# A change to a kernel

A Trainium2 kernel in raw Bass. Each change is traced through the code before it is run; then its result is given, and at the end why.

## The inputs

From the reference program:

~~~python
kernel_name = 'mk_xattn_ffn_d2_seqx_r4_5a370c'
~~~

The reference program's inputs, by name, type and shape:

~~~text
x: float32 [32, 128, 256]
ctx_1024: float32 [32, 128, 256]
mask_BxS_bk1: bool [32, 128]
L0_ffn_w12: float32 [8, 1024, 256]
L0_ffn_w3: float32 [8, 256, 512]
L0_ffn_gate_w: float32 [8, 256]
L1_ffn_w1: float32 [1024, 256]
L1_ffn_b1: float32 [1024]
L1_ffn_w2: float32 [256, 1024]
L1_ffn_b2: float32 [256]
~~~

## The kernel

This version passes the check below. Parts that the changes do not touch are left out, as marked.

~~~python
from contextlib import ExitStack
import concourse.bass as bass
from concourse import mybir
ALU = mybir.AluOpType
ACT = mybir.ActivationFunctionType
DT = mybir.dt
F32, F32R, F16, BF16 = DT.float32, DT.float32r, DT.float16, DT.bfloat16
I32, U32, U8 = DT.int32, DT.uint32, DT.uint8
AX_X = mybir.AxisListType.X
P = 128
T = 32
D = 256
DC = D // P
E = 8
H = 512
HC = H // P
F = 1024
FC = F // P
Q = 4
NQ = T // Q
R = 2 * Q
NR = T // R
NB = 2 * T + E - 1
REGION = T * P + P
SPARE = E * REGION
Z_ROWS = SPARE + (E - 1) * P
ZP = 14
ZB = 4
READ = 8
# ... lines 30 to 41 left out
def after(eng, sem, count):
    if not (isinstance(count, int) and count <= 0):
        eng.wait_ge(sem, count)
# ... lines 45 to 50 left out
class Chain:
    def __init__(self, eng, sem, start):
        self.eng, self.sem, self.start, self.n = eng, sem, start, 0
    def post(self, ins):
        ins.then_inc(self.sem, 1)
        self.n += 1
    def join(self):
        self.eng.wait_ge(self.sem, self.start + self.n)
    def link(self, ins):
        self.post(ins)
        self.join()
def advance(sequence, n):
    for _ in range(n):
# ... lines 64 to 71 left out
    for _ in range(3):
# ... lines 73 to 76 left out
        chain.post(dve.scalar_tensor_tensor(out=u, in0=u, scalar=-0.5, in1=v, op0=ALU.mult, op1=ALU.mult))
        yield
        chain.join()
        chain.post(dve.scalar_tensor_tensor(out=y, in0=u, scalar=1.5, in1=y, op0=ALU.add, op1=ALU.mult))
# ... lines 81 to 93 left out
    chain.post(dve.scalar_tensor_tensor(out=var, in0=a, scalar=0.25, in1=var, op0=ALU.mult, op1=ALU.add))
# ... lines 95 to 97 left out
def at_tile(step, i, k, behind):
    shift, kk = divmod(k - behind, R)
# ... lines 100 to 102 left out
def build(nc, x, c_rows, c_turned, mask, w12, w3, gate, w1, b1, w2, b2, out):
    z_rows = nc.dram_tensor("z_rows", (Z_ROWS, 2 * D), F16, kind="Internal").ap()
    y_rows = nc.dram_tensor("expert_rows", (NB * P, D), F32, kind="Internal").ap()
    whole = ExitStack()
    with whole:
        def sbw(name, shape, dt):
            return whole.enter_context(nc.sbuf_tensor(name, shape, dt))
        def sem(name):
            return whole.enter_context(nc.semaphore(name))
        PS = whole.enter_context(nc.psum_tensor("banks", [P, 8, 512], F32))
        X1 = sbw("x_rows", [P, T, D], F32)
        ident = sbw("ident", [P, P], F32)
        ident16 = sbw("ident16", [P, P], F16)
        rowmask = sbw("rowmask", [P, T], F32)
        place = sbw("places_of_rows", [P, T, 2], U32)
        prob = sbw("prob", [P, 2, T], F32)
        moe = ExitStack()
        whole.enter_context(moe)
        def sbm(name, shape, dt):
            return moe.enter_context(nc.sbuf_tensor(name, shape, dt))
        W12 = sbm("w12_parts", [P, E, 2, DC, 2 * H], F16)
        W3H = sbm("w3_high", [P, E, HC, D], F32R)
        W3L = sbm("w3_low", [P, E, HC, D], F32R)
        blk_inv = sbm("blk_inv", [P, NB], F32)
        blk_exp = sbm("blk_exp", [P, NB], I32)
# ... lines 128 to 136 stand in the diff
    if e == E - 1:
        return w12_raw[:, :]
# ... lines 139 to 154 stand in the diff
        exp_e = sb("expert_id", [P, E + 1])
        exp_base = sb("region_row", [P, E + 1])
        put_at = sb("places_in_regions", [P, T, 2], U32)
# ... lines 158 to 192 stand in the diff
        c_in = [sem("c_in0"), sem("c_in1")]
        w12_in = [sem(f"w12_in{e}") for e in range(E)]
        w3_in0, w3_in = sem("w3_in0"), sem("w3_in")
        g_in, m_in = sem("gate_in"), sem("mask_in")
        ones_made, made, set_up = sem("ones_made"), sem("constants_made"), sem("set_up")
        x_stat, y_made, norms_made = sem("x_stat"), sem("y_made"), sem("norms_made")
        sc_made, sm_made, qp_made, x1_made, x1_stat = (sem(n) for n in (
            "scores_made", "scores_masked", "qproj_made", "x1_made", "x1_stat"))
        z_made, zh_made, zl_made, zt_made, zt_kept, lg_made = (sem(n) for n in (
            "z_made", "z_high_made", "z_low_made", "zt_made", "zt_kept", "logits_made"))
        picked, ranked, put, tables = sem("picked"), sem("ranked"), sem("places_put"), sem("block_tables")
        scattered = [sem(f"z_scattered{k}") for k in range(ZP)]
        zeros_made, tails = sem("zeros_made"), sem("tails_zeroed")
        gap, exped = sem("gap_ready"), sem("gap_exped")
        squared, totalled, scaled = sem("w12_squared"), sem("w12_totalled"), sem("w12_scaled")
        w_high, w3_high, w_low = sem("w12_high"), sem("w3_high"), sem("w_low")
        SCALE = 9
# ... lines 210 to 215 stand in the diff
        spans, col_x, col_z, batch_x, batch_z = [], {}, {}, {}, {}
        n = 0
        for b, (x0, x1, z0, z1) in enumerate(batches):
# ... lines 219 to 223 left out
            spans.append((lo, n))
# ... lines 225 to 228 left out
        ROUTES = ((0, 4), (4, 8), (8, 16), (16, 24), (24, 28), (28, 32))
        route_of = {t: r for r, (t0, t1) in enumerate(ROUTES) for t in range(t0, t1)}
        last_z = [z_step[t1 - 1] for t0, t1 in ROUTES]
        STEPS = last_z[-1] + 8
        SQUARE0 = 9
        def x_row(t):
            return X1[:, t, :]
        def raw12(e):
# ... lines 237 to 245 stand in the diff
                    after(sp, sc_made, 2 * h - 2)
                    u = h % 2
                    sp.dma_start(cT[:, 2 * u:2 * u + 2, :], ctd[:, 2 * h:2 * h + 2, :]).then_inc(c_in[u], 16)
                def load_w12(e):
                    sp.dma_start(raw12(e), w12[:, e, :]).then_inc(w12_in[e], 16)
                def load_w3(e):
                    sp.dma_start(W3L[:, e, :, :].bitcast(F32), w3[:, e, :, :]).then_inc(w3_in if e else w3_in0, 16)
                sp.dma_start(gT[:, :, :], gate).then_inc(g_in, 16)
                sp.dma_start(mf[:, :], mask).then_inc(m_in, 16)
                load_x(0)
                load_c(0)
                load_c(1)
                for g in range(1, 4):
                    load_x(g)
                for s in range(T):
                    if s % 2 == 0 and s // 2 + 2 < T // 2:
                        load_c(s // 2 + 2)
                    if s in (2, 3, 4, 5):
                        load_x(s + 2)
                    if 4 <= s < 4 + 2 * E:
                        (load_w3 if s % 2 else load_w12)(s // 2 - 2)
                sp.wait_ge(zeros_made, 1)
                sp.dma_start(z_rows[SPARE:, :].rearrange("(n p) d -> p n d", p=P),
                             zeros.unsqueeze(1).broadcast_to([P, E - 1, 2 * D])).then_inc(tails, 16)
                sp.wait_ge(tables, 2)
                _, tail = nc.values_load_multi_w_load_instructions(
                    tail_row[0:1, :], engines=(mybir.EngineType.SP,), min_val=0, max_val=SPARE - P,
# ... lines 273 to 284 stand in the diff
                pool.affine_select(out=tri[:, :], in_=ones[:, :], compare_op=ALU.is_ge, fill=0.0,
                                   base=0, pattern=[[1, P]], channel_multiplier=-1).then_inc(made, 1)
                pool.affine_select(out=ident[:, :], in_=ident[:, :], compare_op=ALU.not_equal, fill=1.0,
                                   base=0, pattern=[[-1, P]], channel_multiplier=1).then_inc(made, 1)
                pool.wait_ge(made, 2)
                pool.tensor_copy(ident16[:, :], ident[:, :]).then_inc(made, 1)
                pool.tensor_copy(ones16[:, :], ones[:, :]).then_inc(made, 1)
                pool.affine_select(out=lower16[:, :], in_=ones[:, :], compare_op=ALU.is_gt, fill=0.0,
                                   base=0, pattern=[[1, P]], channel_multiplier=-1).then_inc(made, 1)
                def iota(ap, pattern, base):
                    pool.iota(ap, pattern, base=base, channel_multiplier=0,
                              allow_small_or_imprecise_dtypes=True).then_inc(made, 1)
                iota(rev_e[:, :], [[-1, E]], E)
                iota(exp_e[:, :], [[1, E + 1]], 0)
                iota(exp_base[:, :], [[REGION, E + 1]], 0)
                iota(edge_t[:, :], [[P, T]], 0)
                iota(blk_j[:, :], [[1, NB]], 0)
                def scatter(t):
                    pool.wait_ge(put, PUT * (route_of[t] + 1))
                    pool.wait_ge(zl_made, t + 1)
                    for k in range(2):
# ... lines 306 to 316 stand in the diff
                    act.wait_ge(w12_in[e], 16)
                    cols = slice(half * 2 * H, (half + 1) * 2 * H)
                    a.activation(W3H[:, e, :, :].rearrange("p c d -> p (c d)").bitcast(BF16)[:, cols], raw12(e)[:, cols],
                                 ACT.Square, accum_out=ss[:, n:n + 1]).then_inc(squared, 1)
                def high_w12():
                    act.wait_ge(scaled, SCALE)
                    a.activation(part12(0, 0), raw12(0), ACT.Copy, scale=wsc[:, 0:1]).then_inc(w_high, 1)
                def make_y(t):
# ... lines 325 to 327 left out
                    a.activation(y[:, t % 2, :], x_row(t), ACT.Identity, scale=nsc[:, c:c + 1],
                                 bias=nbi[:, c:c + 1]).then_inc(y_made, 1)
                def make_z(t):
# ... lines 331 to 334 left out
                    a.activation(z[:, t % 2, :], x_row(t), ACT.Identity, scale=nsc[:, c:c + 1],
                                 bias=nbi[:, c:c + 1]).then_inc(z_made, 1)
                def high_z(t):
                    after(act, scattered[t % ZP], 32 * (t // ZP))
                    act.wait_ge(z_made, t + 1)
                    a.activation(zp[:, t % ZP, 0:D], z[:, t % 2, :], ACT.Copy).then_inc(zh_made, 1)
                def keep_zt(t):
                    after(act, lg_made, t - 1)
                    act.wait_ge(zt_made, t + 1)
                    a.activation(zT[:, t % 2, :], PS[:, 4 + t % 2, 0:D], ACT.Copy).then_inc(zt_kept, 1)
                for s in range(STEPS):
# ... lines 346 to 352 left out
                    if SQUARE0 <= s < SQUARE0 + 2 * E:
                        square(s - SQUARE0)
# ... lines 355 to 363 stand in the diff
                    bank = PS[:, t % 2, 0:P]
                    for c in range(DC):
                        chunk = cT[:, t % Q, c * P:(c + 1) * P]
                        pe.matmul(bank, chunk, chunk, start=(c == 0), stop=False)
                    pe.matmul(bank, ident16[:, :], ident16[:, :], start=False, stop=True).then_inc(sc_made, 1)
                def product(t):
                    after(pe, x1_made, t - 1)
                    pe.wait_ge(sm_made, t + 1)
                    pe.wait_ge(y_made, t + 1)
                    pe.matmul(PS[:, 2 + t % 2, 0:D], sm[:, t % 2, :], y[:, t % 2, :], start=True, stop=True)\
                        .then_inc(qp_made, 1)
                def turn_z(t):
                    after(pe, zt_kept, t - 1)
                    pe.wait_ge(z_made, t + 1)
                    for c in range(DC):
                        mm = pe.transpose(PS[:, 4 + t % 2, c * P:(c + 1) * P], z[:, t % 2, c * P:(c + 1) * P], ident[:, :])
                    mm.then_inc(zt_made, 1)
                def logits(t):
                    r = route_of[t]
                    t0 = ROUTES[r][0]
                    if t == t0 and r:
                        pe.wait_ge(picked, PICK * (r - 1) + 1)
                    pe.wait_ge(zt_kept, t + 1)
                    for c in range(DC):
                        mm = pe.matmul(PS[:, 6, (t - t0) * E:(t - t0 + 1) * E], zT[:, t % 2, c * P:(c + 1) * P],
                                       gT[:, c, :], start=(c == 0), stop=(c == DC - 1))
                    mm.then_inc(lg_made, 1)
                def rank(r):
                    t0, t1 = ROUTES[r]
                    tn = t1 + (t1 == T)
                    pe.wait_ge(picked, PICK * (r + 1))
# ... lines 395 to 398 left out
                    for t in range(tn - 1):
                        lo = max(t + 1, t0)
                        mm = pe.matmul(bank[:, (lo - t0) * E:], ones16[:, :],
                                       both[:, t:t + 1, :].broadcast_to([P, tn - lo, E]),
                                       start=False, stop=(t == tn - 2), skip_group_check=True)
                    mm.then_inc(ranked, 1)
                pe.wait_ge(made, 10)
                pe.wait_ge(set_up, SET_UP)
                for s in range(STEPS):
# ... lines 408 to 415 left out
                    if s == T + 2:
                        pe.wait_ge(sm_made, T)
                        pe.wait_ge(squared, 2 * E)
# ... lines 419 to 426 stand in the diff
                        dve.wait_ge(x_in[t // Q], 16)
                    v.bn_stats(stt[:, col_x[t], :], x_row(t)).then_inc(x_stat, 1)
                def mask_scores(t):
                    after(dve, qp_made, t - 1)
                    dve.wait_ge(sc_made, t + 1)
                    v.tensor_tensor(sm[:, t % 2, :], PS[:, t % 2, 0:P], tri[:, :], ALU.mult).then_inc(sm_made, 1)
                def add_product(t):
                    dve.wait_ge(qp_made, t + 1)
                    v.tensor_tensor(x_row(t), PS[:, 2 + t % 2, 0:D], x_row(t), ALU.add).then_inc(x1_made, 1)
                def x1_moments(t):
                    dve.wait_ge(x1_made, t + 1)
                    v.bn_stats(stt[:, col_z[t], :], x_row(t)).then_inc(x1_stat, 1)
# ... lines 439 to 511 left out
                def high_w3():
                    dve.wait_ge(w3_in0, 16)
                    dve.wait_ge(squared, 2)
                    v.tensor_copy(W3H[:, 0, :, :], W3L[:, 0, :, :].bitcast(F32)).then_inc(w3_high, 1)
                def low_w():
                    dve.wait_ge(w3_high, 1)
                    v.tensor_tensor(W3L[:, 0, :, :], W3L[:, 0, :, :].bitcast(F32), W3H[:, 0, :, :].bitcast(F32),
                                    ALU.subtract).then_inc(w_low, 1)
                    dve.wait_ge(w_high, 1)
                    v.scalar_tensor_tensor(out=part12(0, 1), in0=raw12(0), scalar=wsc[:, 0:1],
                                           in1=part12(0, 0), op0=ALU.mult, op1=ALU.subtract).then_inc(w_low, 1)
# ... lines 523 to 558 left out
                def put_down(r):
# ... lines 560 to 571 left out
                    assert ch.n == PUT
                def block_tables():
                    ch = Chain(dve, tables, 0)
                    last = T - ROUTES[-1][0]
                    ch.link(v.tensor_copy(n_e, PS[:, 7, last * E:(last + 1) * E]))
                    ch.post(v.tensor_tensor(tail_row[:, :], n_e, exp_base[:, 0:E], ALU.add))
                    ch.link(v.tensor_tensor(over, n_e.unsqueeze(2).broadcast_to([P, E, T]),
                                            edge_t[:, :].unsqueeze(1).broadcast_to([P, E, T]), ALU.is_gt))
                    ch.link(v.tensor_reduce(nblk, over, AX_X, ALU.add))
# ... lines 581 to 587 stand in the diff
                    ch.link(v.tensor_reduce(be, hot[:, :, 0:E], AX_X, ALU.add))
# ... lines 589 to 610 stand in the diff
                    if z1:
                        v.memset(unit[:, col_z[z0]:col_z[z1 - 1] + 1], 0.375 * Z_SCALE).then_inc(set_up, 1)
                dve.wait_ge(g_in, 16)
                v.tensor_scalar(gT[:, :, :], gT[:, :, :], 1.0 / Z_SCALE, None, ALU.mult).then_inc(set_up, 1)
                dve.wait_ge(m_in, 16)
                v.tensor_scalar(rowmask[:, :], mf[:, :], -NEG_BIG, NEG_BIG, ALU.mult, ALU.add).then_inc(set_up, 1)
# ... lines 617 to 622 left out
                for s in range(STEPS):
# ... lines 624 to 645 left out
                        x1_moments(s - 2)
                    advance(norm_links, NORM)
                    if s - 4 in last_z:
# ... lines 649 to 655 stand in the diff
                        scale()
                    if s == T + 4:
                        high_w3()
# ... lines 659 to 671 stand in the diff
        gl = sb("hidden_T_low", [P, 2, H], F32R)
        ye = sb("expert_out", [P, 2, D])
        z_in = [sem(f"z_turned{n}") for n in range(ZB)]
        ye_out = [sem("ye_out0"), sem("ye_out1")]
        h1_made, h2_made, s_made, g_made = (sem("moe_" + n) for n in ("h1", "h2", "silu", "hidden"))
        win_made = sem("moe_w12_of_block")
        gh_made, gl_made, y_made, ye_made = (sem("moe_" + n) for n in ("hidden_high", "hidden_low", "y", "ye"))
        w_ready, w_steps = sem("moe_experts_ready"), sem("moe_w_steps")
        def block_values(eng, table, j, most):
            _, found = nc.values_load_multi_w_load_instructions(
# ... lines 682 to 698 stand in the diff
                    load(j)
                    if j >= ZB - 1:
                        store(j - ZB + 1)
                for j in range(NB - ZB + 1, NB):
# ... lines 703 to 710 stand in the diff
                    high, low = (part_w12(W12, e, part) for part in range(2))
                    for n in range(4):
                        cols = slice(n * H, (n + 1) * H)
                        ch.link(pool.tensor_scalar(raw[:, cols], raw[:, cols], wsc[:, e:e + 1], None, ALU.mult))
                        ch.link(pool.tensor_copy(high[:, cols], raw[:, cols]))
                        ch.link(pool.tensor_tensor(low[:, cols], raw[:, cols], high[:, cols], ALU.subtract))
                    for c in range(HC):
                        ch.link(pool.tensor_copy(W3H[:, e, c, :], W3L[:, e, c, :].bitcast(F32)))
                        ch.link(pool.tensor_tensor(W3L[:, e, c, :], W3L[:, e, c, :].bitcast(F32),
# ... lines 720 to 730 stand in the diff
                        after(pe, s_made, j - 1)
                        after(pe, g_made, j - 1)
                        pe.wait_ge(z_in[j % ZB], 16 * (j // ZB) + 16)
                def up(j, u):
                    for half, made in ((0, h1_made), (1, h2_made)):
                        for hc in range(HC):
                            at = half * H + hc * P
                            n = 0
                            for c in range(DC):
# ... lines 740 to 746 stand in the diff
                def down(j, u, e):
                    pe.wait_ge(gl_made, j + 1)
                    after(pe, ye_made, j - 1)
                    n = 0
                    for c in range(HC):
                        for gg, w in ((gh, W3L), (gh, W3H), (gl, W3H)):
                            mm = pe.matmul(PS[:, 6 + u, 0:D], gg[:, u, c * P:(c + 1) * P],
                                           w[:, e, c, :].rearrange("p a d -> p (a d)"),
                                           start=(n == 0), stop=(n == 3 * HC - 1))
                            n += 1
# ... lines 757 to 762 stand in the diff
                for j in range(NB):
                    u = j % 2
                    if j % READ == 0:
                        e = [bass.ds(n, 1) for n in block_values(mybir.EngineType.PE, blk_exp, j, E - 1)]
# ... lines 767 to 774 stand in the diff
                    act.wait_ge(h1_made, j + 1)
                    a.activation(s[:, :], PS[:, 1 + 2 * u, :], ACT.Silu, scale=blk_inv[:, j:j + 1])\
                        .then_inc(s_made, 1)
                def round_g(j, u):
                    after(act, y_made, j - 1)
                    act.wait_ge(g_made, j + 1)
                    a.activation(gh[:, u, :], g[:, :], ACT.Copy).then_inc(gh_made, 1)
                def keep_y(j, u):
# ... lines 783 to 788 stand in the diff
                    u = j % 2
                    if j + 1 < NB:
                        silu(j + 1, 1 - u)
# ... lines 792 to 799 stand in the diff
                        e[:] = block_values(mybir.EngineType.DVE, blk_exp, j, E - 1)
                    dve.wait_ge(w_ready, (e[j % READ] & (E - 1)) + 1)
                    after(dve, h2_made, j - 1)
                    v.tensor_copy(win[:, u, :, :, :].rearrange("p a c h -> p (a c h)"),
                                  W12[:, bass.ds(e[j % READ], 1), :, :, :].rearrange("p b a c h -> p (b a c h)")).then_inc(win_made, 1)
                def hidden(j, u):
                    after(dve, gl_made, j)
                    dve.wait_ge(s_made, j + 1)
                    dve.wait_ge(h2_made, j + 1)
                    v.scalar_tensor_tensor(out=g[:, :], in0=PS[:, 2 + 2 * u, :], scalar=blk_inv[:, j:j + 1],
                                           in1=s[:, :], op0=ALU.mult, op1=ALU.mult).then_inc(g_made, 1)
                def rest_g(j, u):
                    after(dve, y_made, j - 1)
# ... lines 813 to 820 stand in the diff
                for j in range(NB):
                    u = j % 2
                    if j + 1 < NB:
                        hidden(j + 1, 1 - u)
                    if j + 3 < NB:
# ... lines 826 to 831 stand in the diff
        def sb(name, shape, dt=F32):
            return st.enter_context(nc.sbuf_tensor(name, shape, dt))
        w1q = sb("w1_ternary", [P, DC, F], F16)
        w2q = sb("w2_ternary", [P, FC, D], F16)
# ... lines 836 to 853 left out
        rows = sb("expert_rows_in", [P, R, 2, D])
# ... lines 855 to 862 left out
        stt = sb("moments1_in", [P, R, 6])
        mean, var, rst, tmp, qsc, qbi = (sb(n, [P, R]) for n in (
# ... lines 865 to 889 left out
        am, al, be, am2, k1, k2, ss = (sb("ffn_" + n, [P, R]) for n in (
            "amax", "alpha", "beta", "amax2", "k1", "k2", "squares"))
        a1, ar, ial, a2, r2, v2, tm2, ah = (sb("ffn_" + n, [P, Q]) for n in (
# ... lines 893 to 900 left out
        links2, t2_made, ht_made, ht_kept_act, ht_kept_dve, y_made, fin_made = (sem("f_" + n) for n in (
# ... lines 902 to 907 left out
        XT, BT, YS = 7, 6, (5, 0)
# ... lines 909 to 916 left out
        def at(i, k):
# ... lines 918 to 920 left out
        with nc.Block() as block:
            @block.sync
            def _(sp):
                def load(i, k):
                    after(sp, o_made, R * i + (k - (R - 1)))
                    sp.dma_start(cTs[:, k, :], ctd[:, at(i, k), :]).then_inc(c_in[k], 16)
                    sp.dma_start(cs[:, k, :], cd[:, at(i, k), :]).then_inc(c_in[k], 16)
                for k in range(R):
                    load(0, k)
                sp.dma_start(b1b[:, :], b1.partition_broadcast(P)).then_inc(b_in, 16)
                sp.dma_start(b2b[:, :], b2.partition_broadcast(P)).then_inc(b_in, 16)
                for n, w in enumerate((w1, w2)):
                    sp.dma_start(wst[:, n, :], w.rearrange("p c w -> p (c w)")).then_inc(w_in[n], 16)
                for i in range(1, NR):
                    for k in range(R):
                        load(i, k)
                for t in range(T):
                    sp.wait_ge(fin_made, t + 1)
                    sp.dma_start(od[:, t, :], fin[:, t % Q, :]).then_inc(o_out[t % Q], 16)
                sp.wait_ge(b_in, 32)
                for k in range(Q):
                    sp.wait_ge(o_out[k], 16 * NQ)
            @block.gpsimd
            def _(pool):
# ... lines 945 to 973 left out
                def add_b2(t):
# ... lines 975 to 977 left out
                    pool.tensor_tensor(xb[:, t % R, :], X1[:, t, :], b2b[:, :], ALU.add).then_inc(xb_made, 1)
# ... lines 979 to 991 left out
            def _(act):
# ... lines 993 to 1038 left out
                def keep_xt(t):
                    after(act, h_made, t - 1)
                    act.wait_ge(xt_made, t + 1)
                    a.activation(x1T[:, t % 2, :], PS[:, XT, 0:P].bitcast(F16), ACT.Identity, bias=magic[:, 2:3]).then_inc(xt_kept, 1)
# ... lines 1043 to 1076 left out
            def _(pe):
                def turn(i, k):
                    after(pe, qt_kept, R * i + (k - 1))
                    pe.wait_ge(q_made, R * i + (k + 1))
                    for c in range(DC):
                        mm = pe.transpose(PS[:, k % 2, c * P:(c + 1) * P], qs[:, k, c * P:(c + 1) * P], ident[:, :])
                    mm.then_inc(qt_made, 1)
                def scores(i, k):
# ... lines 1085 to 1087 left out
                    for c in range(DC):
                        mm = pe.matmul(PS[:, 2, 0:P], qT[:, k % 2, c * P:(c + 1) * P],
# ... lines 1090 to 1111 left out
                def mid_sums():
                    pe.wait_ge(w_sign, 2)
                    pe.wait_ge(mean_made, 2)
                    for c in range(FC):
                        mm = pe.matmul(PS[0:2, 6, 0:D], low_sel[:, :], w2q[:, c, :], start=(c == 0), stop=(c == FC - 1))
# ... lines 1117 to 1124 left out
                def turn_x(t):
                    after(pe, xt_kept, t)
                    pe.wait_ge(t1_made, t + 1)
                    for c in range(DC):
                        mm = pe.transpose(PS[:, XT, 0:P].bitcast(F16)[:, c * P:(c + 1) * P],
                                          low_half(t1[:, t % Q, c * P:(c + 1) * P]), ident16[:, :])
                    mm.then_inc(xt_made, 1)
                def turn_b(b):
                    pe.wait_ge(links1, L1 * (b + 1))
                    after(pe, bt_kept, b)
                    for n in range(Q):
                        mm = pe.transpose(PS[0:3, BT, n * P:(n + 1) * P], ial3[:, n, :].bitcast(F32), ident[:, :])
                    mm.then_inc(bt_made, 1)
                def up(t):
# ... lines 1139 to 1146 left out
                    for half in range(2):
                        mm = pe.matmul(PS[:, 1 + half, :], ialT[:, t // Q % 2, (t % Q) * P:(t % Q + 1) * P],
                                       b3[:, half * 512:(half + 1) * 512], start=False, stop=True)
                    mm.then_inc(h_made, 1)
                def turn_h(t):
                    wait_ht_kept(pe, t - 2)
                    pe.wait_ge(t2_made, t + 1)
                    for c in range(FC):
                        mm = pe.transpose(PS[:, 3 + t % 2, :].bitcast(F16)[:, c * P:(c + 1) * P],
                                          low_half(t2[:, t % 2, c * P:(c + 1) * P]), ident16[:, :])
                    mm.then_inc(ht_made, 1)
                def down(t):
# ... lines 1159 to 1162 left out
                    for c in range(FC):
                        mm = pe.matmul(bank, hT[:, t % 2, c * P:(c + 1) * P], w2q[:, c, :], start=False, stop=(c == FC - 1))
# ... lines 1165 to 1430 left out
def kernel(x, ctx_1024, mask_BxS_bk1, L0_ffn_w12, L0_ffn_w3, L0_ffn_gate_w, L1_ffn_w1, L1_ffn_b1, L1_ffn_w2, L1_ffn_b2):
# ... lines 1432 to 1436 left out
    w12, w3 = np.asarray(L0_ffn_w12), np.asarray(L0_ffn_w3)
# ... lines 1438 to 1451 left out
    for name, a in laid.items():
        a = np.ascontiguousarray(a)
        arrays[f"in_{name}"] = a
        args.append(nc.dram_tensor(f"in_{name}", a.shape, mybir.dt.from_np(a.dtype), kind="ExternalInput").ap())
# ... lines 1456 to 1459 left out
~~~

## The check

Each version is built for the chip and then run in the instruction-level simulator with its race detector on. The run must end, and the outputs must be finite and agree with the reference within bounds. A version can fail by a data race, a semaphore race, a deadlock, NaN or inf, wrong values, a read of memory that it has not written, or a refusal by the build. The simulator fills memory that was never written with NaN and refuses most reads of bytes that still belong to an earlier tile.

## Change 1, to the kernel above

~~~diff
--- before.py
+++ after.py
@@ -128,9 +128,8 @@
         blk_row = sbm("blk_row", [P, NB], I32)
         w12_raw = sbm("w12_last_in", [P, DC * 2 * H], F32)
         wsc = sbm("w12_scale", [P, E], F32)
-        attend0(nc, sem, PS, X1, ident, ident16, rowmask, place, prob, W12, W3H, W3L, w12_raw, wsc, blk_exp,
-                blk_row, blk_inv, z_rows, x, c_turned, gate, mask, w12, w3)
-        experts(nc, sem, PS, W12, W3H, W3L, w12_raw, wsc, blk_inv, blk_exp, blk_row, z_rows, y_rows)
+        layer0(nc, sem, sbm, PS, X1, ident, ident16, rowmask, place, prob, W12, W3H, W3L, w12_raw, wsc, blk_exp,
+               blk_row, blk_inv, z_rows, y_rows, x, c_turned, gate, mask, w12, w3)
         moe.close()
         layer1(nc, sem, PS, X1, ident, ident16, rowmask, prob, place, y_rows, c_rows, c_turned, b1, b2, w1, w2, out)
 def raw_w12(W12, w12_raw, e):
@@ -139,16 +138,31 @@
     return W12[:, e + 1, :, :, :].rearrange("p a c h -> p (a c h)").bitcast(F32)
 def part_w12(W12, e, part):
     return W12[:, e, part, :, :].rearrange("p c h -> p (c h)")
-def attend0(nc, sem, PS, X1, ident, ident16, rowmask, place, prob, W12, W3H, W3L, w12_raw, wsc, blk_exp, blk_row,
-            blk_inv, z_rows, xd, ctd, gate, mask, w12, w3):
+def layer0(nc, sem, sbm, PS, X1, ident, ident16, rowmask, place, prob, W12, W3H, W3L, w12_raw, wsc, blk_exp, blk_row,
+           blk_inv, z_rows, y_rows, xd, ctd, gate, mask, w12, w3):
+    first = sbm("first", [P, T, E], F16)
+    second = sbm("second", [P, T, E], F16)
+    pos = sbm("places", [P, T, 2], F32)
+    moved = sbm("moved", [P, T, E], F32)
+    gone, dl, e2, r2 = (sbm(n, [P, T], F32) for n in ("gone", "gaps", "gap_exps", "gap_sums"))
+    shift = sbm("shift", [P, E + 1], F32)
     st = ExitStack()
     with st:
         def sb(name, shape, dt=F32):
             return st.enter_context(nc.sbuf_tensor(name, shape, dt))
+        cT = sb("c_T", [P, Q, DC * P])
+        work = sb("work", [P, 7 * D + 2 * E])
+        stt = sb("moments_in", [P, 2 * T, 6])
+        msum, mdif, var, rst, tmp, nsc, nbi, unit = (sb(n, [P, 2 * T]) for n in (
+            "mean_sums", "mean_gaps", "vars", "rstds", "tmps", "norm_scales", "norm_biases", "units"))
         ones = sb("ones", [P, P])
+        tri = sb("tri", [P, P])
+        a1 = sb("route_work1", [P, 8, E])
+        a2 = sb("route_work2", [P, 8, E])
+        a3 = sb("route_work3", [P, 8, E])
+        a4 = sb("route_work4", [P, 8, E])
         ones16 = sb("ones16", [P, P], F16)
         lower16 = sb("lower16", [P, P], F16)
-        tri = sb("tri", [P, P])
         gT = sb("gate_T", [P, DC, E])
         mf = sb("mask_in", [P, T], U8)
         rev_e = sb("rev_expert", [P, E])
@@ -158,35 +172,21 @@
         tail_row = sb("tail_row", [P, E], I32)
         edge_t = sb("edges", [P, T])
         blk_j = sb("block_id", [P, NB])
-        cT = sb("c_T", [P, Q, DC * P])
-        work = sb("work", [P, 7 * D + 2 * E])
         y, z, zT = (work[:, 2 * D * n:2 * D * (n + 1)].rearrange("p (u d) -> p u d", u=2) for n in range(3))
         sm = work[:, 6 * D:7 * D].rearrange("p (u s) -> p u s", u=2)
         zp = sb("z_parts", [P, ZP, 2 * D], F16)
-        stt = sb("moments_in", [P, 2 * T, 6])
-        msum, mdif, var, rst, tmp, nsc, nbi, unit = (sb(n, [P, 2 * T]) for n in (
-            "mean_sums", "mean_gaps", "vars", "rstds", "tmps", "norm_scales", "norm_biases", "units"))
         ss = sb("square_sums", [P, 2 * E])
         tot = sb("total", [P, E])
         ti = sb("exponent", [P, E], I32)
         tj = sb("exponent_inv", [P, E], I32)
         winv = sb("w12_unscale", [P, E])
         LG = sb("logits", [P, 8, E])
-        first = sb("first", [P, T, E], F16)
-        second = sb("second", [P, T, E], F16)
         both = sb("both", [P, T, E], F16)
-        a1 = sb("route_work1", [P, 8, E])
-        a2 = sb("route_work2", [P, 8, E])
-        a3 = sb("route_work3", [P, 8, E])
-        a4 = sb("route_work4", [P, 8, E])
         m1, m2, c1, c2 = (sb(n, [P, T]) for n in ("max1", "max2", "code1", "code2"))
-        pos = sb("places", [P, T, 2])
-        sizes = [E * T, NB * (E + 1), NB * (E + 1), NB, NB, T, T, T, E, E, E, E + 1]
-        over, hot, hot2, be, br, dl, e2, r2, n_e, nblk, bend, shift = (
+        sizes = [E * T, NB * (E + 1), NB * (E + 1), NB, NB, E, E, E]
+        over, hot, hot2, be, br, n_e, nblk, bend = (
             work[:, sum(sizes[:n]):sum(sizes[:n + 1])] for n in range(len(sizes)))
-        moved = over.rearrange("p (t e) -> p t e", e=E)
         over = over.rearrange("p (e t) -> p e t", e=E)
-        gone = nsc[:, 0:T]
         hot, hot2 = (a.rearrange("p (j e) -> p j e", e=E + 1) for a in (hot, hot2))
         zeros = cT[:, 0, :].bitcast(F16)
         x_in = [sem(f"x_in{g}") for g in range(NQ)]
@@ -210,6 +210,8 @@
         SET_UP = 9
         NORM = 17
         PICK, PUT = 13, 6
+        TABLES = 17
+        TAILS = 16 * (E + 1)
         batches = ((0, 4, None, None), (4, 8, None, None), (8, 16, None, None), (16, 20, 0, 4), (20, 26, 4, 10),
                    (26, 32, 10, 16), (32, 32, 16, 22), (32, 32, 22, 28), (32, 32, 28, 32))
         batch_step = {1: 1, 2: 4, 3: 6, 4: 12, 5: 18, 6: 24, 7: 30, 8: 34}
@@ -237,9 +239,8 @@
             return raw_w12(W12, w12_raw, e)
         def part12(e, part):
             return part_w12(W12, e, part)
-        with nc.Block() as block:
-            @block.sync
-            def _(sp):
+        if True:
+            def sync0(sp):
                 def load_x(g):
                     sp.dma_start(X1[:, Q * g:Q * g + Q, :], xd[:, Q * g:Q * g + Q, :]).then_inc(x_in[g], 16)
                 def load_c(h):
@@ -273,12 +274,10 @@
                     skip_runtime_bounds_check_because="a region's first row and its count of rows, at most the number of rows")
                 for e in range(E):
                     sp.dma_start(z_rows[bass.ds(tail[e], P), :], zeros).then_inc(tails, 16)
-                sp.wait_ge(tails, 16 * (E + 1))
-                for e in range(E):
-                    sp.wait_ge(w12_in[e], 16)
-                sp.wait_ge(w3_in, 16 * (E - 1))
-            @block.gpsimd
-            def _(pool):
+                for k in range(ZP):
+                    sp.wait_ge(scattered[k], 32 * len(range(k, T, ZP)))
+                sp.wait_ge(tails, TAILS)
+            def pool0(pool):
                 pool.memset(ones[:, :], 1.0).then_inc(ones_made, 1)
                 pool.memset(ident[:, :], 0.0).then_inc(ones_made, 1)
                 pool.wait_ge(ones_made, 2)
@@ -306,11 +305,18 @@
                         pool.indirect_dma_start(z_rows[:, :], bass.IndirectOffsetOnAxis(ap=put_at[:, t, k:k + 1], axis=0),
                                                 zp[:, t % ZP, :], None).then_inc(scattered[t % ZP], 16)
                 for t in range(T):
+                    if t == ROUTES[-1][0]:
+                        pool.wait_ge(w_high, 1)
+                        pool.wait_ge(w_low, 2)
+                        pool.sem_inc(w_ready, 1)
                     scatter(t)
                 for k in range(ZP):
                     pool.wait_ge(scattered[k], 32 * len(range(k, T, ZP)))
-            @block.scalar
-            def _(act):
+                pool.wait_ge(scaled, SCALE)
+                for e in range(E):
+                    pool.wait_ge(w12_in[e], 16)
+                pool.wait_ge(w3_in, 16 * (E - 1))
+            def act0(act):
                 a = nc.scalar
                 def square(n):
                     e, half = divmod(n, 2)
@@ -355,9 +361,8 @@
                     if s == T + 4:
                         high_w12()
                 act.wait_ge(gap, 1)
-                a.activation(e2, dl, ACT.Exp).then_inc(exped, 1)
-            @block.tensor
-            def _(pe):
+                a.activation(e2[:, :], dl[:, :], ACT.Exp).then_inc(exped, 1)
+            def pe0(pe):
                 def scores(t):
                     after(pe, sm_made, t - 1)
                     pe.wait_ge(c_in[t // 2 % 2], 16 * (t // 4) + 16)
@@ -419,8 +424,8 @@
                         pe.matmul(PS[:, 0, 0:2 * E], ones[:, :], ss[:, :], start=True, stop=True).then_inc(totalled, 1)
                     if s - 5 in last_z:
                         rank(last_z.index(s - 5))
-            @block.vector
-            def _(dve):
+            later = []
+            def dve0(dve):
                 v = nc.vector
                 def x_moments(t):
                     if t % Q == 0:
@@ -581,7 +586,7 @@
                     ch.link(v.tensor_tensor_scan(bend, ones[:, 0:E], nblk, 0.0, ALU.mult, ALU.add))
                     ch.post(v.tensor_tensor(shift[:, 0:E], nblk, bend, ALU.subtract))
                     ch.link(v.tensor_scalar(shift[:, E:E + 1], bend[:, E - 1:E], -1.0, None, ALU.mult))
-                    ch.post(v.scalar_tensor_tensor(out=shift, in0=shift, scalar=float(P), in1=exp_base[:, :],
+                    ch.post(v.scalar_tensor_tensor(out=shift[:, :], in0=shift[:, :], scalar=float(P), in1=exp_base[:, :],
                                                    op0=ALU.mult, op1=ALU.add))
                     ch.link(v.tensor_tensor(hot[:, :, 0:E], blk_j[:, :].unsqueeze(2).broadcast_to([P, NB, E]),
                                             bend.unsqueeze(1).broadcast_to([P, NB, E]), ALU.is_ge))
@@ -589,22 +594,25 @@
                     ch.post(v.tensor_scalar(blk_exp[:, :], be, float(E - 1), None, ALU.min))
                     ch.link(v.tensor_tensor(hot, exp_e[:, :].unsqueeze(1).broadcast_to([P, NB, E + 1]),
                                             be.unsqueeze(2).broadcast_to([P, NB, E + 1]), ALU.is_equal))
-                    ch.link(v.tensor_tensor(hot2, hot, shift.unsqueeze(1).broadcast_to([P, NB, E + 1]), ALU.mult))
+                    ch.link(v.tensor_tensor(hot2, hot, shift[:, :].unsqueeze(1).broadcast_to([P, NB, E + 1]), ALU.mult))
                     ch.link(v.tensor_reduce(br, hot2, AX_X, ALU.add))
                     ch.link(v.scalar_tensor_tensor(out=blk_row[:, :], in0=blk_j[:, :], scalar=float(P), in1=br,
                                                    op0=ALU.mult, op1=ALU.add))
                     ch.link(v.tensor_tensor(hot2[:, :, 0:E], hot[:, :, 0:E],
                                             winv[:, :].unsqueeze(1).broadcast_to([P, NB, E]), ALU.mult))
                     ch.link(v.tensor_reduce(blk_inv[:, :], hot2[:, :, 0:E], AX_X, ALU.add))
+                    assert ch.n == TABLES
+                def places():
+                    ch = Chain(dve, tables, TABLES)
                     for k, hot_k in enumerate((first, second)):
-                        ch.link(v.tensor_tensor(moved, hot_k[:, :, :], shift[:, 0:E].unsqueeze(1).broadcast_to([P, T, E]),
+                        ch.link(v.tensor_tensor(moved[:, :, :], hot_k[:, :, :], shift[:, 0:E].unsqueeze(1).broadcast_to([P, T, E]),
                                                 ALU.mult))
-                        ch.link(v.tensor_reduce(gone, moved, AX_X, ALU.add))
-                        ch.link(v.tensor_tensor(place[:, :, k], pos[:, :, k], gone, ALU.subtract))
+                        ch.link(v.tensor_reduce(gone[:, :], moved[:, :, :], AX_X, ALU.add))
+                        ch.link(v.tensor_tensor(place[:, :, k], pos[:, :, k], gone[:, :], ALU.subtract))
                     dve.wait_ge(exped, 1)
-                    ch.link(v.tensor_scalar(r2, e2, 1.0, None, ALU.add))
-                    ch.link(v.reciprocal(prob[:, 0, :], r2))
-                    ch.link(v.tensor_tensor(prob[:, 1, :], e2, prob[:, 0, :], ALU.mult))
+                    ch.link(v.tensor_scalar(r2[:, :], e2[:, :], 1.0, None, ALU.add))
+                    ch.link(v.reciprocal(prob[:, 0, :], r2[:, :]))
+                    ch.link(v.tensor_tensor(prob[:, 1, :], e2[:, :], prob[:, 0, :], ALU.mult))
                 v.memset(unit[:, :], 0.375).then_inc(set_up, 1)
                 dve.wait_ge(set_up, 1)
                 for b, (x0, x1, z0, z1) in enumerate(batches):
@@ -649,7 +657,7 @@
                         advance(choice_links, PICK)
                         if last_z.index(s - 4) == len(ROUTES) - 1:
                             dve.wait_ge(picked, PICK * len(ROUTES))
-                            v.tensor_tensor(dl, m2[:, :], m1[:, :], ALU.subtract).then_inc(gap, 1)
+                            v.tensor_tensor(dl[:, :], m2[:, :], m1[:, :], ALU.subtract).then_inc(gap, 1)
                     if s == T:
                         v.memset(cT[:, 0, :], 0.0).then_inc(zeros_made, 1)
                     if s == T + 3:
@@ -659,13 +667,13 @@
                     if s == T + 5:
                         low_w()
                 block_tables()
-def experts(nc, sem, PS, W12, W3H, W3L, w12_raw, wsc, blk_inv, blk_exp, blk_row, z_rows, y_rows):
+                later.append(places)
     st = ExitStack()
     with st:
         def sb(name, shape, dt=F32):
             return st.enter_context(nc.sbuf_tensor(name, shape, dt))
-        zT = sb("z_turned", [P, ZB, 2 * DC, P], F16)
         win = sb("w12_of_block", [P, 2, 2, DC, 2 * H], F16)
+        zturn = sb("z_turned", [P, ZB, 2 * DC, P], F16)
         s = sb("silu_T", [P, H])
         g = sb("hidden_T", [P, H])
         gh = sb("hidden_T_high", [P, 2, H], F32R)
@@ -682,17 +690,17 @@
                 table[0:1, j:min(j + READ, NB)], engines=(eng,), min_val=0, max_val=most,
                 skip_runtime_bounds_check_because="sums of counts that are at most the number of rows or experts")
             return found
-        with nc.Block() as block:
-            @block.sync
-            def _(sp):
+        if True:
+            def sync1(sp):
                 def load(j):
                     after(sp, h2_made, j - ZB + 1)
-                    sp.dma_start_transpose(zT[:, j % ZB, :, :], z_rows[bass.ds(rows[j], P), :]).then_inc(z_in[j % ZB], 16)
+                    sp.dma_start_transpose(zturn[:, j % ZB, :, :], z_rows[bass.ds(rows[j], P), :]).then_inc(z_in[j % ZB], 16)
                 def store(j):
                     u = j % 2
                     sp.wait_ge(ye_made, j + 1)
                     sp.dma_start(y_rows[j * P:(j + 1) * P, :], ye[:, u, :]).then_inc(ye_out[u], 16)
                 rows = []
+                sp.wait_ge(tables, TABLES)
                 for j in range(NB):
                     if j % READ == 0:
                         rows += block_values(mybir.EngineType.SP, blk_row, j, Z_ROWS - P)
@@ -703,8 +711,7 @@
                     store(j)
                 sp.wait_ge(ye_out[0], 16 * (NB // 2 + 1))
                 sp.wait_ge(ye_out[1], 16 * (NB // 2))
-            @block.gpsimd
-            def _(pool):
+            def pool1(pool):
                 def prepare(e):
                     ch = Chain(pool, w_steps, 20 * (e - 1))
                     raw = raw_w12(W12, w12_raw, e)
@@ -720,11 +727,9 @@
                                                    W3H[:, e, c, :].bitcast(F32), ALU.subtract))
                     assert ch.n == 20
                     pool.sem_inc(w_ready, 1)
-                pool.sem_inc(w_ready, 1)
                 for e in range(1, E):
                     prepare(e)
-            @block.tensor
-            def _(pe):
+            def pe1(pe):
                 def may_go_up(j):
                     if j < NB:
                         pe.wait_ge(win_made, j + 1)
@@ -740,7 +745,7 @@
                                 for zp, wp in ((0, 0), (1, 0), (0, 1)):
                                     k = zp * DC + c
                                     mm = pe.matmul(PS[:, 1 + half + 2 * u, hc * P:(hc + 1) * P],
-                                                   win[:, u, wp, c, at:at + P], zT[:, j % ZB, k, :],
+                                                   win[:, u, wp, c, at:at + P], zturn[:, j % ZB, k, :],
                                                    start=(n == 0), stop=(n == 3 * DC - 1))
                                     n += 1
                         mm.then_inc(made, 1)
@@ -757,6 +762,14 @@
                             if n == 3 * HC - 2:
                                 may_go_up(j + 2)
                     mm.then_inc(y_made, 1)
+                pe.wait_ge(sm_made, T)
+                pe.wait_ge(x1_made, T)
+                pe.wait_ge(zt_kept, T)
+                pe.wait_ge(scaled, SCALE)
+                pe.wait_ge(picked, PICK * len(ROUTES))
+                pe.wait_ge(w3_high, 1)
+                pe.wait_ge(w_low, 2)
+                pe.wait_ge(tables, TABLES)
                 may_go_up(0)
                 up(0, 0)
                 may_go_up(1)
@@ -767,8 +780,7 @@
                     if j + 1 < NB:
                         up(j + 1, 1 - u)
                     down(j, u, e[j % READ])
-            @block.scalar
-            def _(act):
+            def act1(act):
                 a = nc.scalar
                 def silu(j, u):
                     after(act, g_made, j)
@@ -783,6 +795,7 @@
                     after(act, ye_out[u], 8 * (j - u))
                     act.wait_ge(y_made, j + 1)
                     a.activation(ye[:, u, :], PS[:, 6 + u, 0:D], ACT.Copy).then_inc(ye_made, 1)
+                act.wait_ge(tables, TABLES)
                 silu(0, 0)
                 round_g(0, 0)
                 for j in range(NB):
@@ -792,8 +805,7 @@
                     if j + 1 < NB:
                         round_g(j + 1, 1 - u)
                     keep_y(j, u)
-            @block.vector
-            def _(dve):
+            def dve1(dve):
                 v = nc.vector
                 def hold(j, u):
                     if j % READ == 0:
@@ -813,8 +825,14 @@
                     dve.wait_ge(gh_made, j + 1)
                     v.tensor_tensor(gl[:, u, :], g[:, :], gh[:, u, :].bitcast(F32), ALU.subtract).then_inc(gl_made, 1)
                 e = []
+                dve.wait_ge(tables, TABLES)
+                dve.wait_ge(tails, TAILS)
+                dve.wait_ge(exped, 1)
+                dve.wait_ge(w_high, 1)
+                dve.wait_ge(w_low, 2)
                 hold(0, 0)
                 hold(1, 1)
+                later[0]()
                 hidden(0, 0)
                 hold(2, 0)
                 rest_g(0, 0)
@@ -826,6 +844,27 @@
                         hold(j + 3, 1 - u)
                     if j + 1 < NB:
                         rest_g(j + 1, 1 - u)
+        with nc.Block() as block:
+            @block.sync
+            def _(sp):
+                sync0(sp)
+                sync1(sp)
+            @block.gpsimd
+            def _(pool):
+                pool0(pool)
+                pool1(pool)
+            @block.scalar
+            def _(act):
+                act0(act)
+                act1(act)
+            @block.tensor
+            def _(pe):
+                pe0(pe)
+                pe1(pe)
+            @block.vector
+            def _(dve):
+                dve0(dve)
+                dve1(dve)
 def layer1(nc, sem, PS, X1, ident, ident16, rowmask, prob, place, y_rows, cd, ctd, b1, b2, w1, w2, od):
     st = ExitStack()
     with st:
~~~

### Trace

1. The hunks, in order.
- `build`: `attend0` and `experts` become one call, `layer0`, which also takes `sbm` and `y_rows`.
- Header and allocations: `first, second, pos, moved, gone, dl, e2, r2, shift` move to `sbm`. `cT, work, stt`, the norm arrays, `tri` and `a1..a4` move forward. The `work` size list shrinks.
- Constants `TABLES = 17` and `TAILS = 144` appear.
- Block bodies become `sync0, pool0, act0, pe0, dve0`. SP now waits on `scattered` and `tails`. Pool increments `w_ready` before the last route and takes over the weight-DMA waits.
- `block_tables` is split, with `places` put in `later`.
- The second half stays in the same Python function. Its `zT` becomes `zturn`, `win` is allocated first, and its bodies become `sync1 .. dve1`, with new waits at the heads of all but `pool1`.
- One `nc.Block` at the end calls each engine's two bodies.

2. Space, since the total is near the limit. Outer tensors: X1 32768, ident 512, ident16 256, rowmask 128, place 256, prob 256, giving 34176. MoE: W12 65536, W3H and W3L 65536, block tables 852, w12_raw 8192, wsc 32, giving 174324. New `sbm` tensors: 512+512+256+1024+4*128+36 = 2852, giving 177176. The second stack: win 16384, zturn 4096, s 2048, g 2048, gh 4096, gl 4096, ye 2048, or 34816. The sum is 211992 against a limit of about 212,800. The first stack comes to about 34180, which is smaller. The margin is about 800 bytes, and a few dozen bytes of padding do not use it up.

3. Count of `tables`: n_e 1, tail_row 2, over 3, nblk 4, bend 5, shift 6, 7, 8, hot 9, be 10, blk_exp 11, hot 12, hot2 13, br 14, blk_row 15, hot2 16, blk_inv 17. `assert ch.n == TABLES` holds, and `places` starts its chain at 17. TAILS = 16*(1+8) = 144 matches one DMA of spare rows plus eight tails.

4. Overlay of the two stacks. `win` covers bytes 0..16384: cT (4096), work (to 11328), stt (12864), norm arrays (14912), ones, tri (15936), a1 and part of a2. Does `hold(0, 0)` overwrite live data? The zero DMAs read cT, closed by `dve.wait_ge(tails, TAILS)`. Scores read cT, closed through `sc_made` in `mask_scores`. The `ones` matmul is covered by `totalled` before scaling, and `low_w` follows. `places` runs after two holds, but reads `first, second, pos, shift, dl, e2`, all now in `sbm`. `e2` is covered by `exped`. This overlay closes.

5. `zturn` and the tensors after it lie over put_at, tail_row and zp. SP waits for all `scattered[k]` and `tails`, then for `tables` 17, before the first transposed load. The scatters have then read both zp and put_at. ACT and DVE writes to `s` and `g` follow `h1_made`/`h2_made`, which follow `z_in`, hence those waits. PE's first matmul also follows `win_made`. This closes too.

6. Names. `attend0` and `experts` were separate Python scopes; the bodies now share one, and every body is called after both sets of assignments have run. Which names are assigned twice? `zT` was renamed. `s`, `e`, `zp` and `rows` are loop variables or locals inside individual bodies where they would clash. `st` and `sb` are used only while allocating. One remains: `x_stat, y_made, norms_made = sem("x_stat"), sem("y_made"), sem("norms_made")` in the first half, and `gh_made, gl_made, y_made, ye_made = (sem("moe_" + n) ...)` in the second. Neither line is altered.

7. Effect of the rebinding. `make_y` runs `.then_inc(y_made, 1)` and `product` runs `pe.wait_ge(y_made, t + 1)`, both inside nested functions called in the final Block. They look `y_made` up in `layer0` at the call, so both get the semaphore `moe_y`. Section 0 still works: 32 increments from ACT and 32 waits on PE, all consistent. At its end `moe_y` stands at 32, not 0.

8. Section 1 on that value. `keep_y(j, u)`: `act.wait_ge(y_made, j + 1)`. For j = 0 this asks for 1 and the value is 32; for j = 31 it asks for 32, also already met. For j = 32 it asks for 33, which `down(0)` supplies. So the wait is 32 blocks early throughout. `round_g` and `rest_g` have the same defect in `after(..., y_made, j - 1)`, which should protect gh and gl slots from the reader `down(j - 2)`.

9. Does something else order `keep_y(0)` after `down(0)`? ACT's order is silu(0), round_g(0), silu(1), round_g(1), keep_y(0). `round_g(1)` waits `g_made >= 2`, which comes from `hidden(1)`, waiting `gl_made >= 1`, `s_made >= 2`, `h2_made >= 2`. On PE, `h2_made` = 2 comes at the end of `up(1)`, before `down(0)`. Nothing in that path waits on any matmul of `down(0)`. `ye_out[0]` is asked for 0, which `after` skips.

10. The collision. `down(0)` issues twelve matmuls into `PS[:, 6, 0:256]` once `gl_made >= 1` and `up(1)` is past. ACT meanwhile does one `round_g(1)` and then reads `PS[:, 6, 0:D]`. The read and the writes touch one bank and have no ordering edge. The Trainium skill's PSUM page says a TensorE write and a ScalarE read of one bank and quadrant at once is a PSUM collision, and that reads return wrong data; the semaphore must guard the bank.

11. Could it be a semaphore race first? ACT's 32 increments precede all of PE's, since PE passes `wait_ge(y_made, 32)` in `product(31)` before `down`. Each threshold is met by one definite increment, so that suspicion closes. Deadlock? The waits are only weaker, so none arises from this name. Wrong values would follow too, but an unordered access is met first, at block 0.

12. Remaining places, briefly. `pool0` increments `w_ready` after `w_high` 1 and `w_low` 2, and expert 0 needs both. The Pool weight waits precede `prepare`. `later[0]` is filled when `dve0` runs, before `dve1`.

13. Weighing. Space, overlays and counts close. The doubly bound `y_made` leaves `keep_y(0)` without any order against `down(0)` on bank 6, on every schedule; gh and gl reuse is unguarded a few blocks later. The forecast is that a data race on PSUM bank 6 is reported first.

Verdict before the run: it fails with a data race (chance of passing: 3 in 100).

### Result

The version failed with a data race.

~~~text
PsumBankConflict: PSUM bank conflict (core 0): Activation READ(banks) and the earlier PE WRITE(banks) both use PSUM bank 6, partitions 0-31, and nothing orders them: the earlier instruction is PE instruction #478 and engine Activation is only synchronized with PE instructions through #466.
Prior Instruction I-3371 :  PE Matmult out=[dt.float32@banks_set+3072:[[4096, 128], [1, 256]]] in=[dt.float32r@w3_high_set:R[PE_tmp_3368][[8192, 128], [1, 256]], dt.float32r@hidden_T_low_set+384:[[1024, 128], [1, 128]]] start_tensor_calc=False stop_tensor_calc=True tile_size=(128, 128) tile_position=(0, 0)  update:S[moe_y]++1
Current Instruction I-1932 : ACT Activation wait:S[moe_y]>=1 out=[dt.float32@expert_out_set:[[512, 128], [1, 256]]] in=[dt.float32@banks_set+3072:[[4096, 128], [1, 256]], 0, 1, 0] func=ActivationFunctionType.Copy  update:S[moe_ye]++1
~~~

## Trying a fix

Steps 6 to 10 found this. `Activation READ(banks)` is `keep_y(0)` waiting `moe_y>=1`, already met by `make_y`. PE #478 is the last matmul of `down(0)` into bank 6; Activation knows PE only through #466, twelve instructions earlier. The second half needs its own name for `moe_y`.

~~~diff
--- before.py
+++ after.py
@@ -684,5 +684,5 @@
         h1_made, h2_made, s_made, g_made = (sem("moe_" + n) for n in ("h1", "h2", "silu", "hidden"))
         win_made = sem("moe_w12_of_block")
-        gh_made, gl_made, y_made, ye_made = (sem("moe_" + n) for n in ("hidden_high", "hidden_low", "y", "ye"))
+        gh_made, gl_made, moe_y_made, ye_made = (sem("moe_" + n) for n in ("hidden_high", "hidden_low", "y", "ye"))
         w_ready, w_steps = sem("moe_experts_ready"), sem("moe_w_steps")
         def block_values(eng, table, j, most):
@@ -762,5 +762,5 @@
                             if n == 3 * HC - 2:
                                 may_go_up(j + 2)
-                    mm.then_inc(y_made, 1)
+                    mm.then_inc(moe_y_made, 1)
                 pe.wait_ge(sm_made, T)
                 pe.wait_ge(x1_made, T)
@@ -789,10 +789,10 @@
                         .then_inc(s_made, 1)
                 def round_g(j, u):
-                    after(act, y_made, j - 1)
+                    after(act, moe_y_made, j - 1)
                     act.wait_ge(g_made, j + 1)
                     a.activation(gh[:, u, :], g[:, :], ACT.Copy).then_inc(gh_made, 1)
                 def keep_y(j, u):
                     after(act, ye_out[u], 8 * (j - u))
-                    act.wait_ge(y_made, j + 1)
+                    act.wait_ge(moe_y_made, j + 1)
                     a.activation(ye[:, u, :], PS[:, 6 + u, 0:D], ACT.Copy).then_inc(ye_made, 1)
                 act.wait_ge(tables, TABLES)
@@ -822,5 +822,5 @@
                                            in1=s[:, :], op0=ALU.mult, op1=ALU.mult).then_inc(g_made, 1)
                 def rest_g(j, u):
-                    after(dve, y_made, j - 1)
+                    after(dve, moe_y_made, j - 1)
                     dve.wait_ge(gh_made, j + 1)
                     v.tensor_tensor(gl[:, u, :], g[:, :], gh[:, u, :].bitcast(F32), ALU.subtract).then_inc(gl_made, 1)
~~~

With the rename, `make_y` and `product` count on the first half's semaphore, while `moe_y` starts at 0 and rises only at the end of each `down`. Then `keep_y`, `round_g` and `rest_g` wait for the matmuls they need. All five uses in the second half are printed. No space or count changes. The remaining risk is a later fault in the overlay or in left-out lines; the waits at the heads of the second bodies appear to cover the overlay. Chance of passing: 88 in 100.

The patched version passed the check.

The run confirms that `moe_y_made` restores the order between `down(j)` and `keep_y(j)`, and that no second fault shows in the check; the patched version was not run on a chip. The patch cures the fault and gives up nothing of the merge. "All five uses in the second half" is false: there are one binding and four uses. The renames in `round_g` and `rest_g` were not tested alone.

## Why change 1 failed

The rule comes from the Trainium skill's PSUM page: accesses by TensorE and ScalarE to one bank and quadrant must be ordered. Before the change, `attend0` and `experts` were separate functions, so each body kept its own `y_made`. A chip would be harmed (not run): the read is no longer held back and can store unfinished sums, and an overlapping access raises `PSUM_COLLISION` with wrong data.

The trace in hindsight. The forecast was right. Steps 6 to 9 decided it: the double binding, the 32 early increments, and no path from `down(0)` to `keep_y(0)`.

Step 13 is false in "gh and gl reuse is unguarded a few blocks later". `round_g(2)` needs `g_made` 3, so `hidden(2)` and `h2_made` 3, the end of `up(2)`, which PE issues after `down(0)`; `rest_g(2)` follows through `gh_made` 3. Matmuls complete in order, so both slots stay guarded although their `y_made` waits come 32 counts too early.

Step 4 is false in "reads `first, second, pos, shift, dl, e2`": `places` never reads `dl`; ACT's `Exp` does.

The recounts 211992, 17 and 144 hold. The patched version passes, which settles the doubts on space and overlays for the check.

To carry over. When two kernel functions are merged into one Python scope and their engine bodies run after all the assignments, list every name bound in both halves, semaphores included. For each shared counter, work out its value when the second half starts.
